# A change to a kernel

A Trainium2 kernel in raw Bass for eight cores. Each change is traced through the code before it is run; then its result is given, and at the end why.

## The reference

~~~python
import numpy as np
import jax
import jax.numpy as jnp
def _softmax(x, axis=-1):
    return jax.nn.softmax(x, axis=axis)
def _gelu(x):
    return jax.nn.gelu(x, approximate=True)
def _silu(x):
    return jax.nn.silu(x)
def _sigmoid(x):
    return jax.nn.sigmoid(x)
def _layernorm(x, axis=-1, eps=1e-5):
    m = jnp.mean(x, axis=axis, keepdims=True)
    v = jnp.var(x, axis=axis, keepdims=True)
    return (x - m) / jnp.sqrt(v + eps)
def _scatter_add(tgt, idx, src, axis=0):
    return tgt.at[idx].add(src)
def _segment_sum(src, seg, n):
    return jax.ops.segment_sum(src, seg, n)
kernel_name = 'mk_prb_d1_jaxref_2048_d7b596'
def setup_inputs(seed: int = 0):
    np.random.seed(seed)
    _w = jnp.asarray
    def _L0_attn_setup():
        import jax, jax.numpy as jnp
        import numpy as np
        B, S, D = (2, 2048, 2048)
        N_HEADS, N_KV_HEADS = (16, 4)
        HEAD_DIM = D // N_HEADS
        def _apply_rope(xh, positions):
            Dh = xh.shape[-1]
            half = Dh // 2
            freqs = 1.0 / 10000.0 ** (jnp.arange(half, dtype=jnp.float32) / half)
            angles = positions[:, None].astype(jnp.float32) * freqs[None, :]
            cos, sin = (jnp.cos(angles), jnp.sin(angles))
            xp = xh.reshape(*xh.shape[:-1], half, 2)
            x0, x1 = (xp[..., 0], xp[..., 1])
            r0 = x0 * cos - x1 * sin
            r1 = x0 * sin + x1 * cos
            return jnp.stack([r0, r1], axis=-1).reshape(xh.shape)
        key = jax.random.key(seed)
        ks = jax.random.split(key, 5)
        x = jax.random.normal(ks[0], (B, S, D), dtype=jnp.float32)
        W_q = jax.random.normal(ks[1], (D, D), dtype=jnp.float32) * 0.02
        W_k = jax.random.normal(ks[2], (D, N_KV_HEADS * HEAD_DIM), dtype=jnp.float32) * 0.02
        W_v = jax.random.normal(ks[3], (D, N_KV_HEADS * HEAD_DIM), dtype=jnp.float32) * 0.02
        W_o = jax.random.normal(ks[4], (D, D), dtype=jnp.float32) * 0.02
        return {'x': x, 'W_q': W_q, 'W_k': W_k, 'W_v': W_v, 'W_o': W_o}
    _L0_attn_in = _L0_attn_setup()
    def _L0_ffn_setup():
        import jax, jax.numpy as jnp
        import numpy as np
        HIDDEN = 2048
        INTER = 8192
        B, S = (4, 1024)
        def _qmatmul(x, w_int8, scale):
            y = jnp.einsum('bsh,ho->bso', x, w_int8.astype(x.dtype))
            return y * scale
        key = jax.random.key(seed)
        ks = jax.random.split(key, 7)
        x = jax.random.normal(ks[0], (B, S, HIDDEN), dtype=jnp.float32)
        w_gate = jax.random.randint(ks[1], (HIDDEN, INTER), -128, 128, dtype=jnp.int32).astype(jnp.int8)
        w_up = jax.random.randint(ks[2], (HIDDEN, INTER), -128, 128, dtype=jnp.int32).astype(jnp.int8)
        w_down = jax.random.randint(ks[3], (INTER, HIDDEN), -128, 128, dtype=jnp.int32).astype(jnp.int8)
        s_gate = jax.random.uniform(ks[4], (INTER,), dtype=jnp.float32) * 0.02 + 0.001
        s_up = jax.random.uniform(ks[5], (INTER,), dtype=jnp.float32) * 0.02 + 0.001
        s_down = jax.random.uniform(ks[6], (HIDDEN,), dtype=jnp.float32) * 0.02 + 0.001
        return {'x': x, 'w_gate': w_gate, 'w_up': w_up, 'w_down': w_down, 's_gate': s_gate, 's_up': s_up, 's_down': s_down}
    _L0_ffn_in = _L0_ffn_setup()
    _d = {
        "L0_attn_x": _L0_attn_in["x"],
        "L0_attn_W_q": _L0_attn_in["W_q"],
        "L0_attn_W_k": _L0_attn_in["W_k"],
        "L0_attn_W_v": _L0_attn_in["W_v"],
        "L0_attn_W_o": _L0_attn_in["W_o"],
        "L0_ffn_w_gate": _L0_ffn_in["w_gate"],
        "L0_ffn_w_up": _L0_ffn_in["w_up"],
        "L0_ffn_w_down": _L0_ffn_in["w_down"],
        "L0_ffn_s_gate": _L0_ffn_in["s_gate"],
        "L0_ffn_s_up": _L0_ffn_in["s_up"],
        "L0_ffn_s_down": _L0_ffn_in["s_down"],
    }
    _x0 = _d["L0_attn_x"]
    _d["L0_attn_x"] = jax.random.normal(jax.random.fold_in(jax.random.key(seed), 1), (8, 2048, 2048), dtype=_x0.dtype)
    del _x0
    return _d
def reference(L0_attn_x, L0_attn_W_q, L0_attn_W_k, L0_attn_W_v, L0_attn_W_o, L0_ffn_w_gate, L0_ffn_w_up, L0_ffn_w_down, L0_ffn_s_gate, L0_ffn_s_up, L0_ffn_s_down):
    def _L0_attn_ref(x, W_q, W_k, W_v, W_o):
        import jax, jax.numpy as jnp
        import numpy as np
        B, S, D = (2, 2048, 2048)
        N_HEADS, N_KV_HEADS = (16, 4)
        HEAD_DIM = D // N_HEADS
        def _apply_rope(xh, positions):
            Dh = xh.shape[-1]
            half = Dh // 2
            freqs = 1.0 / 10000.0 ** (jnp.arange(half, dtype=jnp.float32) / half)
            angles = positions[:, None].astype(jnp.float32) * freqs[None, :]
            cos, sin = (jnp.cos(angles), jnp.sin(angles))
            xp = xh.reshape(*xh.shape[:-1], half, 2)
            x0, x1 = (xp[..., 0], xp[..., 1])
            r0 = x0 * cos - x1 * sin
            r1 = x0 * sin + x1 * cos
            return jnp.stack([r0, r1], axis=-1).reshape(xh.shape)
        b, s, d = x.shape
        positions = jnp.arange(s)
        rep = N_HEADS // N_KV_HEADS
        Q = (x @ W_q).reshape(b, s, N_HEADS, HEAD_DIM).transpose(0, 2, 1, 3)
        K = (x @ W_k).reshape(b, s, N_KV_HEADS, HEAD_DIM).transpose(0, 2, 1, 3)
        V = (x @ W_v).reshape(b, s, N_KV_HEADS, HEAD_DIM).transpose(0, 2, 1, 3)
        Qr = _apply_rope(Q, positions)
        K_rep = jnp.tile(K, (1, rep, 1, 1))
        V_rep = jnp.tile(V, (1, rep, 1, 1))
        Kr = _apply_rope(K_rep, positions)
        scores = jnp.einsum('bhqd,bhkd->bhqk', Qr, Kr) / HEAD_DIM ** 0.5
        weights = jax.nn.softmax(scores, axis=-1)
        out = jnp.einsum('bhqk,bhkd->bhqd', weights, V_rep)
        out = out.transpose(0, 2, 1, 3).reshape(b, s, d)
        return out @ W_o
    def _L0_ffn_ref(x, w_gate, w_up, w_down, s_gate, s_up, s_down):
        import jax, jax.numpy as jnp
        import numpy as np
        HIDDEN = 2048
        INTER = 8192
        B, S = (4, 1024)
        def _qmatmul(x, w_int8, scale):
            y = jnp.einsum('bsh,ho->bso', x, w_int8.astype(x.dtype))
            return y * scale
        gate = jax.nn.silu(_qmatmul(x, w_gate, s_gate))
        up = _qmatmul(x, w_up, s_up)
        fuse = gate * up
        return _qmatmul(fuse, w_down, s_down)
    x = L0_attn_x
    xn = _layernorm(x, axis=-1)
    x = x + _L0_attn_ref(xn, L0_attn_W_q, L0_attn_W_k, L0_attn_W_v, L0_attn_W_o) + _L0_ffn_ref(xn, L0_ffn_w_gate, L0_ffn_w_up, L0_ffn_w_down, L0_ffn_s_gate, L0_ffn_s_up, L0_ffn_s_down)
    return x
~~~

## The kernel

This version passes the check below. Parts that the changes do not touch are left out, as marked.

~~~python
import contextlib
import math
import numpy as np
import concourse.bass as bass
import concourse.mybir as mybir
from concourse.bass_utils import run_bass_kernel_spmd
F32 = mybir.dt.float32
BF16 = mybir.dt.bfloat16
I8 = mybir.dt.int8
AF = mybir.ActivationFunctionType
ALU = mybir.AluOpType
AX = mybir.AxisListType
S = 2048
D = 2048
H = 16
G = 4
DC = 16
HB = 8
NT = 4
TS = 512
IC = 64
NP = 2
RING = 7
WO_RING = 6
CH = 4
UNITS = 96
LEAD = 80
LAST = 87 * 56 - 28
STEPS = 263
NEG_CBOUND = -1.02 / (2.0 * math.sqrt(128.0))
INV_SQRT_HD = 1.0 / math.sqrt(128.0)
W11, W22, WS2, WS5, WS6, WS7, WS1 = range(7)
X11, X22, XP1, XM3, XM4, XP6, XP7 = range(7)
class Sem:
    def __init__(self, h):
        self.h = h
        self.n = 0
def build_program():
    nc = bass.Bass("TRN2", target_bir_lowering=False)
    dt = nc.dram_tensor
    x_nat = dt("x_nat", [S, D], F32, kind="ExternalInput").ap()
    xTd = dt("xT", [D, S], F32, kind="ExternalInput").ap()
    wqd = dt("wq", [H, 128, DC, 128], F32, kind="ExternalInput").ap()
    wkd = dt("wk", [G, 128, DC, 128], F32, kind="ExternalInput").ap()
    wvd = dt("wv", [128, DC, 512], F32, kind="ExternalInput").ap()
    wod = dt("wo", [DC, 128, DC, 128], F32, kind="ExternalInput").ap()
    wgd = dt("wg8", [IC // 2, 128, 6, HB, 128], I8, kind="ExternalInput").ap()
    wud = dt("wu8", [IC // 2, 128, 6, HB, 128], I8, kind="ExternalInput").ap()
    wdd = dt("wd8", [CH * HB, 128, 6, HB, 128], I8, kind="ExternalInput").ap()
    sgd = dt("sg", [128, IC], F32, kind="ExternalInput").ap()
    sud = dt("su", [128, IC], F32, kind="ExternalInput").ap()
    sdd = dt("sd", [128, DC], F32, kind="ExternalInput").ap()
    cosd = dt("cosT", [128, S], F32, kind="ExternalInput").ap()
    sind = dt("sinT", [128, S], F32, kind="ExternalInput").ap()
    idd = dt("ident", [128, 128], F32, kind="ExternalInput").ap()
    outd = dt("outT", [D, S], F32, kind="ExternalOutput").ap()
# ... lines 57 to 63 left out
    def wait(eng, *tokens):
        for tok in tokens:
            if tok is None:
                continue
            sem, val = tok
            if val > 0 and waited[eng].get(id(sem), 0) < val:
                waited[eng][id(sem)] = val
                streams[eng].append(lambda e, h=sem.h, v=val: e.wait_ge(h, v))
    stack = contextlib.ExitStack()
    with stack:
        mksem = lambda name: Sem(stack.enter_context(nc.semaphore(name)))
        done_by = {"t": mksem("s_t"), "v": mksem("s_v"), "s": mksem("s_s"), "g": mksem("s_g")}
        def op(eng, build):
            sem = done_by[eng]
            sem.n += 1
            streams[eng].append(lambda e, b=build, h=sem.h: b(e).then_inc(h, 1))
            return (sem, sem.n)
        def dma(eng, lane, build):
            lane.n += 16
            streams[eng].append(lambda e, b=build, h=lane.h: b(e).then_inc(h, 16))
            return (lane, lane.n)
        def mm(out, lhsT, rhs, start, stop):
            streams["t"].append(lambda t, o=out, l=lhsT, r=rhs, a=start, z=stop: t.matmul(
                o, l, r, start=a, stop=z, skip_group_check=True))
        def mm_last(out, lhsT, rhs, start, stop):
            return op("t", lambda t, o=out, l=lhsT, r=rhs, a=start, z=stop: t.matmul(
                o, l, r, start=a, stop=z, skip_group_check=True))
        top = [nc.sbuf_base + 31 & ~31]
        def place(name, shape, dtype, offset=None):
            size = 4 if dtype == F32 else 2
            for n in shape[1:]:
                size *= n
            if offset is None:
                offset = top[0]
                top[0] += size + 31 & ~31
            return nc.alloc_sbuf_tensor_at(name, shape, dtype, offset=offset)
        def region(size):
            at = top[0]
            top[0] += size
            return at
        KB = 1024
# ... lines 105 to 124 left out
        wv_sb = place("wv_sb", [128, DC, 512], BF16, a_r[0] + 48 * KB)
        xn = [place("xn%d" % i, [128, DC, TS], BF16, a_r[1] + 16 * KB * i) for i in range(NT)]
        cos_sb = [place("cos_sb%d" % i, [128, TS], F32, a_kv + 4 * KB * i) for i in range(NT)]
        sin_sb = [place("sin_sb%d" % i, [128, TS], F32, a_kv + 4 * KB * i + 2 * KB) for i in range(NT)]
# ... lines 129 to 135 left out
        def small(name, shape, dtype=F32):
            size = 4 if dtype == F32 else 2
            for n in shape[1:]:
                size *= n
            at[0] += size + 31 & ~31
            assert at[0] <= a_et + 16 * KB
            return place(name, shape, dtype, at[0] - (size + 31 & ~31))
# ... lines 143 to 175 left out
        ps_s = stack.enter_context(nc.psum_tensor("ps_s", [128, 2, 512], F32))
        ps_av = stack.enter_context(nc.psum_tensor("ps_av", [128, 512], F32))
        ps_m = stack.enter_context(nc.psum_tensor("ps_m", [128, 512], F32))
# ... lines 179 to 199 left out
            def __init__(self, sources, first, gates):
                self.sources, self.first, self.gates = sources, first, gates
                self.loaded, self.used = [], []
            def request(self, n):
                while len(self.loaded) <= min(n, len(self.sources) - 1):
                    k = len(self.loaded)
                    i = (self.first + k) % RING
                    wait("g", *([self.used[k - RING]] if k >= RING else self.gates[i]))
                    self.loaded.append(dma("g", l_ring[i], lambda g, d=ring[i], s=self.sources[k]: g.dma_start(
                        d[:], s)))
            def take(self, n):
                wait("t", self.loaded[n])
                return ring[(self.first + n) % RING]
            def release(self, n, done):
                assert n == len(self.used)
                self.used.append(done)
                self.request(n + RING)
# ... lines 217 to 227 left out
        def set_of(u):
            return u % 2
        def on_vector(u):
            kinds = [kind for kind, i in units[max(u - 2, 0):u + 1]]
            return u == 1 or "down" in kinds[:-1] or kinds[-2:] == ["up", "down"]
        def load_operands(u, k):
            s, (kind, i) = set_of(u), units[u]
            first = 2 if k == CROSS else 0
            src = quarters[kind][i][:, first:first + 2]
            wait("g", w_free[s][k])
            w_ready[s][k] = dma("g", l_w[s][k], lambda g: g.dma_start(wab[s][:, 2 * k:2 * k + 2], src))
        def add_operands(u, k):
            s, (kind, i) = set_of(u), units[u]
            first = 4 if k == CROSS else 2
            src = quarters[kind][i][:, first:first + 2]
            wait("g", w_ready[s][k])
            w_ready[s][k] = dma("g", l_w[s][k], lambda g: g.dma_start(
                wab[s][:, 2 * k:2 * k + 2], src, accum_op=ALU.add))
            if k == CROSS:
                w_ready[s][SUM5] = w_ready[s][CROSS]
# ... lines 248 to 274 left out
        x_loaded = [None] * 16
        def load_x(i):
            wait("y", x_free[i % 4])
            x_loaded[i] = dma("y", l_x[i % 4], lambda y, b=i % 4, r=i * 128: y.dma_start(
                x_t[b][:], x_nat[r:r + 128, :]))
# ... lines 280 to 282 left out
        def load_cs(t):
            dma("y", l_cs[t], lambda y: y.dma_start(cos_sb[t][:], cosd[:, t * TS:t * TS + TS]))
            cs_loaded[t] = dma("y", l_cs[t], lambda y: y.dma_start(sin_sb[t][:], sind[:, t * TS:t * TS + TS]))
# ... lines 286 to 297 left out
        def ln_stats(i):
            p, q = i // 2 % 2, i % 2
            wait("v", x_loaded[i], st6_free[q], nmr_free[p])
            for c in range(4):
                last = op("v", lambda v, b=i % 4, cc=c, qq=i % 2: v.bn_stats(
                    st6[qq][:, cc, :], x_t[b][:, cc * 512:cc * 512 + 512]))
            wait("v", last)
            st6_free[q] = op("v", lambda v, pp=p, qq=q: v.bn_aggr(mv[pp][:, qq, :], st6[qq][:]))
            return st6_free[q]
# ... lines 307 to 319 left out
        def ln_apply(i, scale_ready):
            p, q = i // 2 % 2, i % 2
            wait("s", scale_ready, x_loaded[i], rows_free[i % 4])
            rows_ready[i] = op("s", lambda s: s.activation(
                xn_tm[i % 4][:], x_t[i % 4][:], AF.Identity,
                bias=nmr[p][:, q:q + 1], scale=rstd[p][:, q:q + 1]))
            x_free[i % 4] = rows_ready[i]
        def ln_transpose(i, halves):
            t, sub = i // 4, i % 4
            wait("t", rows_ready[i])
            for half in range(2):
                b = t_turn[0] % 2
                t_turn[0] += 1
                wait("t", t_free[b])
                for k in range(8):
                    done = op("t", lambda t_, bb=b, kk=k, d=half * 8 + k, q=i % 4: t_.transpose(
                        ps_t[bb][:, kk, :], xn_tm[q][:, d * 128:d * 128 + 128], ident[:]))
                eng = halves[half]
                wait(eng, done)
                dst = xn[t][:, half * 8:half * 8 + 8, sub * 128:sub * 128 + 128]
                if eng == "v":
                    t_free[b] = op("v", lambda v, d=dst, bb=b: v.tensor_copy(d, ps_t[bb][:]))
                else:
                    t_free[b] = op("s", lambda s, d=dst, bb=b: s.activation(d, ps_t[bb][:], AF.Copy))
                cols_ready[i][half] = t_free[b]
            rows_free[i % 4] = done
            if i % 4 == 3 and t >= NP:
                for a in range(4):
                    wait("y", *cols_ready[4 * t + a])
                spilled[t - NP] = dma("y", l_spill[t - NP], lambda y: y.dma_start(xscr[t - NP], xn[t][:]))
        spilled = [None, None]
        m_free = [None]
        av_free = [None]
        s_free = [None, None]
        with contextlib.ExitStack() as pro:
            ps_t = [pro.enter_context(nc.psum_tensor("ps_t%d" % i, [128, 8, 128], BF16)) for i in range(2)]
            ps_k = [pro.enter_context(nc.psum_tensor("ps_k%d" % i, [128, 512], F32)) for i in range(2)]
# ... lines 357 to 363 left out
            behind = []
            def norms(left):
                while len(behind) > left:
                    squared, k, dst, within = behind.pop(0)
                    wait("t", squared, m_free[0])
                    summed = mm_last(ps_m[:], within[:], sqb[k][:], True, True)
                    sq_free[k] = summed
                    wait("v", summed)
                    m_free[0] = op("v", lambda v, d=dst: v.reduce_max(d, ps_m[:], axis=AX.X))
            def rotated(n, t, dst, biggest, between=()):
                w = proj.take(n)
                b, r = b_turn[0] % 3, b_turn[0] % 2
                b_turn[0] += 1
                bank = banks[b]
                wait("t", *bank_free[b])
                for a in range(4 * t, 4 * t + 4):
                    wait("t", *cols_ready[a])
                for d in range(DC - 1):
                    mm(bank[:], w[:, d, :], xn[t][:, d, :], d == 0, False)
                done = mm_last(bank[:], w[:, DC - 1, :], xn[t][:, DC - 1, :], False, True)
                norms(1)
                for f in between:
                    f()
                wait("v", done, cs_loaded[t], rp_free[r])
                op("v", lambda v: v.tensor_mul(rpa[r][:], bank[:], cos_sb[t][:]))
                op("v", lambda v: v.tensor_mul(rpb[r][0:64, :], bank[64:128, :], sin_sb[t][0:64, :]))
                freed = op("v", lambda v: v.tensor_mul(rpb[r][64:128, :], bank[0:64, :], sin_sb[t][64:128, :]))
                if n < G:
                    wait("s", freed, sq_free[r])
                    squared = op("s", lambda s: s.activation(sqb[r][:], bank[:], AF.Square))
                    behind.append((squared, r, biggest, ones))
                else:
                    k, at_ = (n * NT + t) // 2 % 2, t % 2 * 64
                    wait("s", freed, sq_free[k])
                    op("s", lambda s: s.activation(sqb[k][at_:at_ + 64, :], bank[0:64, :], AF.Square))
                    squared = op("s", lambda s: s.activation(squ[k][at_:at_ + 64, :], bank[64:128, :], AF.Square))
                bank_free[b] = (squared,)
                wait("g", freed, st_free[r])
                rp_free[r] = op("g", lambda g: g.tensor_add(kst[r][:], rpa[r][:], rpb[r][:]))
                if n >= G and t % 2:
                    wait("g", squared)
                    both = op("g", lambda g: g.tensor_add(sqb[k][:], sqb[k][:], squ[k][:]))
                    behind.append((both, k, biggest, halves))
                wait("y", rp_free[r])
                st_free[r] = dma("y", l_kst[r], lambda y: y.dma_start(dst, kst[r][:]))
                return done
            def v_rows(t, sub, between=()):
                vb, tc = sub % 2, 4 * t + sub
                wait("t", wv_loaded, s_free[vb])
                for d in range(DC - 1):
                    mm(ps_s[:, vb, :], xn[t][:, d, sub * 128:sub * 128 + 128], wv_sb[:, d, :], d == 0, False)
                done = mm_last(ps_s[:, vb, :], xn[t][:, DC - 1, sub * 128:sub * 128 + 128],
                               wv_sb[:, DC - 1, :], False, True)
                norms(1)
                wait("s", done, vs_free[sub])
                s_free[vb] = op("s", lambda s: s.activation(vst[sub][:], ps_s[:, vb, :], AF.Copy))
                wait("y", s_free[vb])
                vs_free[sub] = dma("y", l_vst[sub], lambda y: y.dma_start(
# ... lines 422 to 424 left out
                return done
            def keys(t, g, between=()):
                done = rotated(g, t, kscr[g][:, t * TS:t * TS + TS], kmaxs[:, g, t:t + 1], between)
                if t == NT - 1:
                    proj.release(g, done)
                return done
            seen = {}
            def look(i):
                def run():
                    seen[i] = ln_stats(i)
                return run
            def rows(i):
                def run():
                    ln_apply(i, ln_scale(i // 2 % 2, i % 2, 1, seen[i]))
                    if 8 <= i < 12:
                        load_x(i + 4)
                return run
            def cols(i):
                return lambda: ln_transpose(i, ("s", "v"))
            for i in range(4):
                stats = ln_stats(i)
                ln_apply(i, ln_scale(i // 2 % 2, i % 2, 1, stats))
                load_x(i + 4)
                if i == 0:
                    load_cs(0)
                if i:
                    ln_transpose(i - 1, ("s", "s") if i < 3 else ("v", "v"))
            ln_transpose(3, ("s", "v"))
            load_cs(1)
            look(4)()
            rows(4)()
            keys(0, 0)
            wait("g", x_loaded[5])
            wv_loaded = dma("g", l_wv, lambda g: g.dma_start(wv_sb[:], wvd))
            keys(0, 1, [cols(4), look(5)])
            keys(0, 2, [rows(5), look(6)])
            keys(0, 3, [cols(5), rows(6), look(7)])
            rows(7)()
            cols(6)()
            cols(7)()
            for dst, src in ((sg_sb, sgd), (su_sb, sud), (sd_sb, sdd)):
                scales = dma("y", l_const, lambda y, d=dst, s=src: y.dma_start(d[:], s))
            groups = [(keys, 1, k) for k in range(4)] + [(v_rows, t, k) for t in (0, 1) for k in range(4)]
            groups += [(what, t, k) for t in (2, 3) for what in (keys, v_rows) for k in range(4)]
            beside = {4: [look(8)], 5: [rows(8), look(9)], 6: [cols(8), rows(9), look(10)],
                      7: [cols(9), rows(10), look(11)], 8: [cols(10), rows(11), look(12)],
                      9: [cols(11), rows(12), look(13)], 10: [rows(13), look(14)], 11: [cols(12), rows(14), look(15)],
                      12: [cols(13), rows(15)], 13: [cols(14)], 14: [cols(15)]}
            for n, (what, t, k) in enumerate(groups):
                v_last = what(t, k, beside.get(n, ()))
                if n < 2:
                    load_x(2 * n + 8)
                    load_x(2 * n + 9)
                if n in (8, 13):
                    load_cs(2 + n // 13)
                if n == 13:
                    wait("g", x_loaded[15])
                    proj.request(RING - 1)
            wait("v", scales)
            op("v", lambda v: v.tensor_scalar_mul(sgh[:], sg_sb[:], 0.5))
            wait("v", (done_by["v"], done_by["v"].n))
            scale_tables = op("v", lambda v: v.tensor_mul(sgu[:], sgh[:], su_sb[:]))
            wait("v", scale_tables)
            wait("s", scales)
            pair_rows = (rows_ready[15], rows_free[3], v_last)
            wait("s", *pair_rows)
            wait("v", *pair_rows)
            X = xop
            xop_ready = []
            sums = [(XP1, xn[0], 0, xn[1], HB, ALU.add), (XM3, xn[1], 0, xn[1], HB, ALU.subtract),
                    (XM4, xn[0], HB, xn[0], 0, ALU.subtract), (XP6, xn[0], 0, xn[1], 0, ALU.add),
                    (XP7, xn[0], HB, xn[1], HB, ALU.add)]
            for h in range(H):
                for t in range(NT):
                    done = rotated(G + h, t, qscr[h, t], qmax2[:, h % G, h // G, t // 2:t // 2 + 1])
                proj.release(G + h, done)
                if h == 0:
                    xop_ready.append(op("s", lambda s: s.activation(X[:, X11], xn[0][:, 0:HB, :], AF.Copy)))
                    xop_ready.append(op("s", lambda s: s.activation(X[:, X22], xn[1][:, HB:DC, :], AF.Copy)))
                if h % 2 and sums:
                    slot, one, d1, two, d2, how = sums.pop(0)
                    xop_ready.append(op("v", lambda v, s=slot, a=one, i=d1, b=two, k=d2, f=how: v.tensor_tensor(
                        X[:, s], a[:, i:i + HB, :], b[:, k:k + HB, :], f)))
                if h == 10:
                    op("s", lambda s: s.activation(spare[:, 1:2], isq_sb[:], AF.Exp))
                if h == 10:
                    w_free[0][:2] = proj.used[13:15]
                    load_operands(0, PLAIN)
                    load_operands(0, CROSS)
                if h == 11:
                    w_free[0][SUM67] = proj.used[15]
                    load_operands(0, SUM67)
                    add_operands(0, CROSS)
                if h == 12:
                    w_free[0][DIFF] = proj.used[16]
                    sum_operands(0, DIFF)
                    add_operands(0, SUM67)
                if h == 14:
                    w_free[1][:2] = proj.used[17:19]
                    load_operands(1, PLAIN)
                    load_operands(1, CROSS)
                init = dma("y", l_init, lambda y, d=h * 128: y.dma_start(outd[d:d + 128, :], xTd[d:d + 128, :]))
            w_free[1][2:] = [proj.used[19]] * 2
            pro_free = [[t_free[0]], [t_free[1]], list(bank_free[0]), list(bank_free[1])]
            av_free[0] = bank_free[2][0]
            def finish_norms():
                norms(0)
                wait("v", m_free[0])
                for t in range(2):
                    for k in (0, 64):
                        last = op("v", lambda v, a=64 * t, t=t, k=k: v.tensor_copy(
                            qmaxs[k:k + 64, :, :, t::2], qmax2[a:a + 64]))
                wait("v", last)
                kmax_ready = op("v", lambda v: v.reduce_max(kmax[:], kmaxs[:], axis=AX.X))
                wait("v", kmax_ready)
                for g in range(G):
                    bias_ready = op("v", lambda v, g=g: v.tensor_scalar(
                        bias[:, g], qmaxs[:, g], kmax[:, g:g + 1], NEG_CBOUND, ALU.add, ALU.mult))
                wait("s", bias_ready)
                wait("g", bias_ready)
        ps_f = [stack.enter_context(nc.psum_tensor("ps_f%d" % i, [128, 512], F32)) for i in range(4)]
# ... lines 546 to 549 left out
        def take_ost():
            b = ost_turn[0] % 3
            ost_turn[0] += 1
            return b
        def add_to_output(p, dc, b, cols, written):
            wait("g", written, out_last.get((p, dc), init))
            t0 = 2 * p * TS
            out_last[p, dc] = ost_free[b] = dma("g", l_out[b], lambda g: g.dma_start(
                outd[dc * 128:dc * 128 + 128, t0 + cols.start * TS:t0 + cols.stop * TS].rearrange(
                    "q (t s) -> q t s", s=TS), ost[b][:, cols], accum_op=ALU.add))
        th_free = [None] * 4
        roles = [0, 1, 2, 3]
# ... lines 562 to 566 left out
        def ffn(p, x_ready, att_ready, hooks):
# ... lines 568 to 576 left out
            def request_wo(n):
                i = n % WO_RING
                wait("g", wo_used[n - WO_RING] if n >= WO_RING else wo_gates[i // 2])
                wo_loaded.append(dma("g", l_wo[i], lambda g, f=wod[n ^ 1]: g.dma_start(wo_sb[i][:], f)))
            def project(j):
                if (p, j) == (NP - 1, HB - 1):
# ... lines 583 to 588 left out
                for n in (2 * j, 2 * j + 1):
                    dc = n ^ 1
                    b = staged.pop(dc)
                    plain = (p, n) == (NP - 1, DC - 1)
                    if plain:
# ... lines 594 to 597 left out
                    for tile in range(2):
                        bank, free = wo_banks[(2 * n + tile) % 4]
                        wait("t", wo_loaded[n], *free, *att_ready[tile])
                        for k in range(DC):
                            how = (bank, w[:, k, :], att[tile][k // HB][:, k % HB, :], k == 0, k == DC - 1)
                            if k < DC - 1:
                                mm(*how)
                                yield
                        done = mm_last(*how)
                        while later:
                            later.pop(0)()
                        wait("v", done, ost_written[dc, tile])
                        added = op("v", lambda v, b=b, t=tile, k=bank: v.tensor_add(
                            ost[b][:, t, :], ost[b][:, t, :], k))
                        free[:] = [added]
                        if plain:
                            wait("y", added)
                            dma("y", l_final, lambda y, b=b, t=tile: y.dma_start(
                                outd[dc * 128:dc * 128 + 128, (2 * p + t) * TS:(2 * p + t + 1) * TS], ost[b][:, t]))
                        if n == DC - 1 and tile == 0:
                            kv_free[:] = [[done], [done]]
                        if tile == 0:
                            yield
                    wo_used.append(done)
                    if n + 4 < DC:
                        request_wo(n + 4)
                    if not plain:
                        add_to_output(p, dc, b, slice(0, 2), added)
                    if n in hooks:
                        hooks[n](done)
                    yield
                wo_done[0] = done
            def product(u, slot, piece, x, bank, start, stop, needs):
                w = wab[set_of(u)]
                X = fop if units[u][0] == "down" else xop
                wait("t", w_ready[set_of(u)][piece], *needs, *([fop_ready[x]] if X is fop else x_ready[x]))
                for d in range(HB - 1):
                    mm(ps_f[bank][:], w[:, slot, d, :], X[:, x, d, :], start and d == 0, False)
                    yield
                done = mm_last(ps_f[bank][:], w[:, slot, HB - 1, :], X[:, x, HB - 1, :], False, stop)
                due, later[:] = later[:], []
                for f in due:
                    f()
                return done
            def on_u(build):
                wait("v", u_last[0])
                u_last[0] = op("v", build)
                return u_last[0]
            def gate_result(ic, k, src, ready, freed):
                def squash():
                    wait("s", ready, th_free[k])
                    tanh = op("s", lambda s: s.activation(
                        th[k][:], src[:], AF.Tanh, scale=sgh[:, ic:ic + 1]))
                    def close():
                        wait("v", ready, tanh)
                        th_ready[k] = op("v", lambda v: v.scalar_tensor_tensor(
                            th[k][:], th[k][:], 1.0, src[:], ALU.add, ALU.mult))
                        freed(th_ready[k])
                    later.append(close)
                if k in (0, 3):
                    later.append(squash)
                else:
                    squash()
            def up_result(ic, k, src, ready, freed):
                i = ic // 2 % HB
                wait("v", ready, th_ready[k], fop_read[0])
                slot = {0: X11, 1: XP6, 2: XM4, 3: X22}[k]
                th_free[k] = op("v", lambda v: v.scalar_tensor_tensor(
                    fop[:, slot, i, :], src[:], sgu[:, ic:ic + 1], th[k][:], ALU.mult, ALU.mult))
                fop_ready[slot] = th_free[k]
                freed(th_free[k])
                def combine(dst, one, two, how):
                    wait("v", fop_ready[one], fop_ready[two])
                    fop_ready[dst] = op("v", lambda v: v.tensor_tensor(
                        fop[:, dst, i, :], fop[:, one, i, :], fop[:, two, i, :], how))
                if k == 1:
                    combine(XM3, XP6, X22, ALU.subtract)
                if k == 2:
                    combine(XP7, XM4, X22, ALU.add)
                if k == 0:
                    combine(XP1, X11, X22, ALU.add)
                    combine(XP6, XP6, X11, ALU.add)
                    combine(XM4, XM4, X11, ALU.subtract)
            def down_result(j, k, src, ready, freed):
                dc, tile = 2 * (j % HB) + k // 2, k % 2
                def scale():
                    b = staged[dc] = staged[dc] if dc in staged else take_ost()
                    wait("s", ready, ost_free[b])
                    written = op("s", lambda s: s.activation(
                        ost[b][:, tile, :], src[:], AF.Identity, scale=sd_sb[:, dc:dc + 1]))
                    freed(written)
                    if j // HB == CH - 1:
                        ost_written[dc, tile] = written
                    elif tile == 0:
                        del staged[dc]
                        later.append(lambda: add_to_output(p, dc, b, slice(0, 2), written))
                later.append(scale)
            def result(u, k, bank, ready, freed):
                kind, i = units[u]
                if kind == "down":
                    down_result(i, k, ps_f[bank], ready, freed)
                else:
                    (gate_result if kind == "gate" else up_result)(2 * i + k // 2, k, ps_f[bank], ready, freed)
            def from_u(u, k, bank, sign, done):
                wait("v", done, u_last[0])
                c = op("v", lambda v: v.tensor_tensor(ps_f[bank][:], ps_f[bank][:], U[:], sign))
                def freed(tok):
                    f_free[bank] = [tok]
                result(u, k, bank, c, freed)
            def to_u(u, k, bank, done):
                take = lambda v: v.tensor_sub(U[:], U[:], ps_f[bank][:])
                def freed(tok):
                    f_free[bank] = [tok if units[u][0] == "down" else on_u(take)]
                if units[u][0] == "down":
                    wait("v", done)
                    done = on_u(take)
                result(u, k, bank, done, freed)
            def adds(u, k):
                if u < NP * UNITS and not on_vector(u):
                    add_operands(u, k)
            def sums(u, k):
                if u < NP * UNITS and (k == DIFF or on_vector(u)):
                    sum_operands(u, k)
            def loads(u, k):
                if u < NP * UNITS and not (k == SUM67 and on_vector(u)):
                    load_operands(u, k)
            for u in range(p * UNITS, p * UNITS + UNITS):
# ... lines 725 to 729 left out
                wait("s", done, m3_free[0])
                copied = op("s", lambda s, b=A: s.activation(m3[:], ps_f[b][:], AF.Copy))
                yield
                done = yield from product(u, WS2, CROSS, X11, B, True, False, f_free[B])
                wait("v", done, copied)
                m2_read = m3_free[0] = on_u(lambda v, a=B: v.tensor_add(U[:], m3[:], ps_f[a][:]))
# ... lines 736 to 742 left out
                m1_read = on_u(lambda v, c=C: v.tensor_add(U[:], U[:], ps_f[c][:]))
                sums(u + 1, DIFF)
                yield
                done = yield from product(u, WS6, SUM67, XP6, Dk, True, True, f_free[Dk])
# ... lines 747 to 751 left out
                adds(u + 1, SUM67)
                sums(u + 1, SUM67)
                yield
                done = yield from product(u, WS5, SUM5, X22, A, False, True, [copied])
                free[CROSS] = m5_done = done
                loads(u + 2, CROSS)
                to_u(u, 1, A, done)
                sums(u + 1, CROSS)
                yield
                done = yield from product(u, W22, PLAIN, XM4, B, False, True, [m2_read])
                free[PLAIN] = done
                loads(u + 2, PLAIN)
                to_u(u, 2, B, done)
                sums(u + 1, SUM5)
                yield
                done = yield from product(u, WS7, SUM67, XP7, C, True, True, [m1_read])
                free[SUM67] = done
                loads(u + 2, SUM67)
                if kind == "down" and i % HB == HB - 1:
                    fop_read[0] = done
                if last_up:
# ... lines 773 to 775 left out
                yield
                if kind == "down" and i // HB == CH - 1:
                    yield from project(i % HB)
        kv_free = [[], []]
# ... lines 780 to 785 left out
        def attention(p):
            kv_ready = [None] * G
            qr_ready = [None, None]
            def load_kv(g):
                b = g % 2
                wait("y", *kv_free[b])
                dma("y", l_kv[b], lambda y: y.dma_start(kr[b][:], kscr[g]))
                kv_ready[g] = dma("y", l_kv[b], lambda y: y.dma_start(vt[b][:], vscr[:, g]))
            def load_qr(j):
                g, r, t = j // 8, j % 8 // 2, 2 * p + j % 2
                wait("y", qr_free[j % 2])
                qr_ready[j % 2] = dma("y", l_qr[j % 2], lambda y: y.dma_start(qr[j % 2][:], qscr[r * G + g, t]))
# ... lines 798 to 800 left out
            ahead = None
            closing = None
            def weigh():
                j, i, e = ahead
                g, k = j // 8, (8 * j + i) % 4
                b = g % 2
                wait("t", e)
                if i == 0:
                    wait("t", av_free[0])
                mm(ps_av[:], vt[b][:, 2 * i, :], expT[:, k, 0:TS], i == 0, False)
                done = mm_last(ps_av[:], vt[b][:, 2 * i + 1, :], expT[:, k, TS:2 * TS], False, i == 7)
                exp_used[k].append(done)
                kv_free[b] = [done]
                return done
            def evacuate(av_done):
                wait("s", av_done, avs_free[0])
                av_free[0] = op("s", lambda s: s.activation(av_sb[:], ps_av[:], AF.Copy))
                return av_free[0]
            def fold(acc, summed):
                wait("g", summed)
                return op("g", lambda g: g.tensor_add(acc[:, 0:TS], acc[:, 0:TS], acc[:, TS:]))
            def shift(c):
                acc = c["acc"]
                wait("s", c["sum"])
                c["sum"] = op("s", lambda s: s.activation(acc[0:64, TS:], acc[64:128, 0:TS], AF.Copy))
            def split(c):
                acc = c["acc"]
                wait("g", c["sum"])
                f = op("g", lambda g: g.tensor_add(acc[0:64, 0:TS], acc[0:64, 0:TS], acc[0:64, TS:]))
                wait("g", f, hl_free[0])
                f = op("g", lambda g: g.tensor_copy(hl[0:64, :], acc[0:64, 0:TS]))
                wait("g", f)
                c["low"] = acc_free[c["j"] % 2] = op("g", lambda g: g.tensor_sub(
                    lo[0:64, :], acc[0:64, 0:TS], hl[0:64, :]))
            def lower(c):
                wait("s", c["low"], hl_free[0])
                c["parts"] = op("s", lambda s: s.activation(hl[64:128, :], lo[0:64, :], AF.Copy))
            def total(c):
                wait("t", c["parts"], m_free[0])
                hl_free[0] = mm_last(ps_m[:], ones[:], hl[:], True, True)
                invert(c, 0)
            def invert(c, half):
                wait("v", hl_free[0])
                cols = slice(half * 256, half * 256 + 256)
                c["inverse"] = op("v", lambda v: v.reciprocal(ps_m[:, cols], ps_m[:, cols]))
            def normalise(c):
                j = c["j"]
                h, t = j % 8 // 2 * G + j // 8, 2 * p + j % 2
                wait("v", c["av"], c["inverse"], ao_free[j % 2])
                avs_free[0] = m_free[0] = op("v", lambda v: v.tensor_mul(ao[j % 2][:], av_sb[:], ps_m[:]))
                wait("y", avs_free[0])
                ao_free[j % 2] = dma("y", l_ao[j % 2], lambda y: y.dma_start(ascr[t, :, h, :], ao[j % 2][:]))
            ending = {1: shift, 2: split, 3: lower, 4: total, 5: lambda c: invert(c, 1), 6: normalise}
            for j in range(32):
                g, r, t = j // 8, j % 8 // 2, 2 * p + j % 2
                q, b = qr[j % 2], g % 2
                acc, summed = (acc_0, acc_1)[j % 2], None
                for i in range(8):
                    k = (8 * j + i) % 4
                    wait("t", *s_free)
                    wait("t", qr_ready[j % 2], kv_ready[g])
                    mm(ps_s[:, 0, :], kr[b][:, 256 * i:256 * i + 128], q[:], True, True)
                    done = mm_last(ps_s[:, 1, :], kr[b][:, 256 * i + 128:256 * i + 256], q[:], True, True)
                    wait("s", done, *exp_used[k])
                    e = op("s", lambda s, kk=k, gg=g, rr=r, tt=t: s.activation(
                        expT[:, kk, :], ps_s[:], AF.Exp, bias=bias[:, gg, rr, tt:tt + 1], scale=isq_sb[:]))
                    s_free[:] = [e]
                    exp_used[k] = []
                    if i == 7:
                        qr_free[j % 2] = done
                    if i == 0 and j + 1 < 32:
                        load_qr(j + 1)
                    if closing is not None and i in ending:
                        ending[i](closing)
                    if i == 0:
                        first_e = e
                    else:
                        eng = "v" if i < 3 else "g"
                        wait(eng, e, *((first_e, acc_free[j % 2]) if i == 1 else (summed,)))
                        one = expT[:, (k + 3) % 4, :] if i == 1 else acc[:]
                        summed = op(eng, lambda x, d=acc, o=one, kk=k: x.tensor_add(d[:], o, expT[:, kk, :]))
                        exp_used[k].append(summed)
                        if i == 1:
                            exp_used[(k + 3) % 4].append(summed)
                    if i == 7:
                        summed = fold(acc, summed)
                    if ahead is not None:
                        av_done = weigh()
                        if ahead[1] == 7:
                            closing = dict(pending, av=evacuate(av_done))
                    if i == 2 and j % 8 == 0 and g + 1 < G:
                        load_kv(g + 1)
                    ahead = (j, i, e)
                    if i == 7:
                        pending = dict(sum=summed, j=j, acc=acc)
                    yield
            closing = dict(pending, av=evacuate(weigh()))
            yield
            for i in sorted(ending):
                ending[i](closing)
                yield
        last_pool = (done_by["g"], done_by["g"].n)
        spills = [(l, l.n) for l in l_spill]
        stores = [(l, l.n) for l in (*l_kst, *l_vst)] + spills
        last_t = (done_by["t"], done_by["t"].n)
        wait("y", (done_by["v"], done_by["v"].n), *stores)
        x_ready = {slot: xop_ready for slot in range(7)}
        for p in range(NP):
            att_steps = attention(p)
            next(att_steps)
            n_mm = n_step = 0
            att_ready = [[], []]
            hooks = {}
            if p + 1 < NP:
                next_ready = {}
                def load_raw(slot, src):
                    def load(used):
                        wait("y", x_read[0], *spilled)
                        next_ready[slot] = [dma("y", l_xop[slot], lambda y: y.dma_start(xop[:, slot], src))]
                    return load
                def combine(used, dst, one, two, how):
                    wait("v", used, *next_ready[one], *next_ready[two])
                    next_ready[dst] = [op("v", lambda v: v.tensor_tensor(xop[:, dst], xop[:, one], xop[:, two], how))]
                def combined(*whats):
                    def run(used):
                        for what in whats:
                            combine(used, *what)
                    return run
                hooks = {1: load_raw(X22, xscr[1, :, HB:DC]), 2: load_raw(X11, xscr[0, :, 0:HB]),
                         4: load_raw(XM3, xscr[1, :, 0:HB]), 6: load_raw(XM4, xscr[0, :, HB:DC]),
                         11: combined((XP1, X11, X22, ALU.add)),
                         13: combined((XP6, X11, XM3, ALU.add), (XM3, XM3, X22, ALU.subtract)),
                         15: combined((XP7, XM4, X22, ALU.add), (XM4, XM4, X11, ALU.subtract))}
            for _ in ffn(p, x_ready, att_ready, hooks):
                n_mm += 1
                if p == 0 and n_mm == HB:
                    finish_norms()
                    wait("s", last_pool, *stores)
                    wait("v", last_pool, last_t, *spills)
                while n_step < min(STEPS, STEPS * (n_mm - LEAD) // (LAST - LEAD)):
                    next(att_steps)
                    n_step += 1
                if n_step == STEPS and not att_ready[0]:
                    for (bank, free), tok in zip(wo_banks, (s_free[0], s_free[0], av_free[0], m_free[0])):
                        free[:] = [tok]
                    wait("y", *[(done_by[e], done_by[e].n) for e in "tvsg"], *[(l, l.n) for l in l_ao])
                    for tile in range(2):
                        for half in range(2):
                            dma("y", l_att[tile], lambda y, d=att[tile][half],
                                f=ascr[2 * p + tile, :, half * HB:half * HB + HB]: y.dma_start(d[:], f))
                        att_ready[tile].append((l_att[tile], l_att[tile].n))
            if p + 1 < NP:
                x_ready = next_ready
                s_free[:] = [free[0] for bank, free in wo_banks[:2]]
                av_free[0], m_free[0] = wo_banks[2][1][0], wo_banks[3][1][0]
                wait("s", wo_done[0])
                wait("v", wo_done[0])
        for lane in (*l_out, l_final):
            wait("y", (lane, lane.n))
        with nc.Block() as block_:
            @block_.tensor
            def _(t):
                for f in streams["t"]:
                    f(t)
            @block_.vector
            def _(v):
                for f in streams["v"]:
                    f(v)
            @block_.scalar
            def _(s):
                for f in streams["s"]:
                    f(s)
            @block_.gpsimd
            def _(g):
                for f in streams["g"]:
                    f(g)
            @block_.sync
            def _(y):
                for f in streams["y"]:
                    f(y)
# ... lines 981 to 993 left out
    def quarters(w):
        w = w.transpose(0, 4, 1, 2, 3, 5)
        return np.ascontiguousarray(np.stack(
            [w[:, :, a, b] for a, b in ((0, 0), (1, 1), (1, 0), (0, 1), (1, 1), (0, 0))], axis=2))
# ... lines 998 to 1013 left out
def kernel(L0_attn_x, L0_attn_W_q, L0_attn_W_k, L0_attn_W_v, L0_attn_W_o,
# ... lines 1015 to 1026 left out
    for c in range(8):
        m = dict(shared)
        m["x_nat"] = np.ascontiguousarray(x[c])
        m["xT"] = np.ascontiguousarray(x[c].T)
        in_maps.append(m)
    res = run_bass_kernel_spmd(nc, in_maps, core_ids=list(range(8)))
    out = np.stack([np.asarray(res.results[c]["outT"]).T for c in range(8)], axis=0)
    return np.ascontiguousarray(out.astype(np.float32))
~~~

## The check

Each version is built for the chip and then run in the instruction-level simulator with its race detector on. The run must end, and the outputs must be finite and agree with the reference within bounds. A version can fail by a data race, a semaphore race, a deadlock, NaN or inf, wrong values, a read of memory that it has not written, or a refusal by the build. The simulator fills memory that was never written with NaN and refuses most reads of bytes that still belong to an earlier tile.

## Change 1, to the kernel above

~~~diff
--- before.py
+++ after.py
@@ -26,7 +26,7 @@
 UNITS = 96
 LEAD = 80
 LAST = 87 * 56 - 28
-STEPS = 263
+STEPS = 265
 NEG_CBOUND = -1.02 / (2.0 * math.sqrt(128.0))
 INV_SQRT_HD = 1.0 / math.sqrt(128.0)
 W11, W22, WS2, WS5, WS6, WS7, WS1 = range(7)
@@ -456,12 +456,16 @@
             keys(0, 0)
             wait("g", x_loaded[5])
             wv_loaded = dma("g", l_wv, lambda g: g.dma_start(wv_sb[:], wvd))
-            keys(0, 1, [cols(4), look(5)])
-            keys(0, 2, [rows(5), look(6)])
-            keys(0, 3, [cols(5), rows(6), look(7)])
-            rows(7)()
-            cols(6)()
-            cols(7)()
+            keys(0, 1, [cols(4)])
+            for i in (5, 6, 7):
+                look(i)()
+                rows(i)()
+            keys(0, 2)
+            keys(0, 3)
+            for i in (5, 6, 7):
+                cols(i)()
+            load_x(8)
+            load_x(9)
             for dst, src in ((sg_sb, sgd), (su_sb, sud), (sd_sb, sdd)):
                 scales = dma("y", l_const, lambda y, d=dst, s=src: y.dma_start(d[:], s))
             groups = [(keys, 1, k) for k in range(4)] + [(v_rows, t, k) for t in (0, 1) for k in range(4)]
@@ -473,8 +477,7 @@
             for n, (what, t, k) in enumerate(groups):
                 v_last = what(t, k, beside.get(n, ()))
                 if n < 2:
-                    load_x(2 * n + 8)
-                    load_x(2 * n + 9)
+                    load_x(n + 10)
                 if n in (8, 13):
                     load_cs(2 + n // 13)
                 if n == 13:
@@ -494,17 +497,21 @@
             sums = [(XP1, xn[0], 0, xn[1], HB, ALU.add), (XM3, xn[1], 0, xn[1], HB, ALU.subtract),
                     (XM4, xn[0], HB, xn[0], 0, ALU.subtract), (XP6, xn[0], 0, xn[1], 0, ALU.add),
                     (XP7, xn[0], HB, xn[1], HB, ALU.add)]
+            copies = [(slot, src, i) for slot, src in ((X11, xn[0][:, 0:HB, :]), (X22, xn[1][:, HB:DC, :]))
+                      for i in range(0, HB, 2)]
+            sums = [(slot, one, d1 + i, two, d2 + i, i, how) for slot, one, d1, two, d2, how in sums for i in (0, HB // 2)]
             for h in range(H):
                 for t in range(NT):
                     done = rotated(G + h, t, qscr[h, t], qmax2[:, h % G, h // G, t // 2:t // 2 + 1])
+                    if copies:
+                        slot, src, i = copies.pop(0)
+                        xop_ready.append(op("s", lambda s, k=slot, f=src, i=i: s.activation(
+                            X[:, k, i:i + 2, :], f[:, i:i + 2, :], AF.Copy)))
                 proj.release(G + h, done)
-                if h == 0:
-                    xop_ready.append(op("s", lambda s: s.activation(X[:, X11], xn[0][:, 0:HB, :], AF.Copy)))
-                    xop_ready.append(op("s", lambda s: s.activation(X[:, X22], xn[1][:, HB:DC, :], AF.Copy)))
-                if h % 2 and sums:
-                    slot, one, d1, two, d2, how = sums.pop(0)
-                    xop_ready.append(op("v", lambda v, s=slot, a=one, i=d1, b=two, k=d2, f=how: v.tensor_tensor(
-                        X[:, s], a[:, i:i + HB, :], b[:, k:k + HB, :], f)))
+                if h and sums:
+                    slot, one, d1, two, d2, i, how = sums.pop(0)
+                    xop_ready.append(op("v", lambda v, s=slot, a=one, j=d1, b=two, k=d2, i=i, f=how: v.tensor_tensor(
+                        X[:, s, i:i + HB // 2, :], a[:, j:j + HB // 2, :], b[:, k:k + HB // 2, :], f)))
                 if h == 10:
                     op("s", lambda s: s.activation(spare[:, 1:2], isq_sb[:], AF.Exp))
                 if h == 10:
@@ -839,9 +846,9 @@
                 wait("t", c["parts"], m_free[0])
                 hl_free[0] = mm_last(ps_m[:], ones[:], hl[:], True, True)
                 invert(c, 0)
-            def invert(c, half):
+            def invert(c, quarter):
                 wait("v", hl_free[0])
-                cols = slice(half * 256, half * 256 + 256)
+                cols = slice(quarter * 128, quarter * 128 + 128)
                 c["inverse"] = op("v", lambda v: v.reciprocal(ps_m[:, cols], ps_m[:, cols]))
             def normalise(c):
                 j = c["j"]
@@ -850,7 +857,8 @@
                 avs_free[0] = m_free[0] = op("v", lambda v: v.tensor_mul(ao[j % 2][:], av_sb[:], ps_m[:]))
                 wait("y", avs_free[0])
                 ao_free[j % 2] = dma("y", l_ao[j % 2], lambda y: y.dma_start(ascr[t, :, h, :], ao[j % 2][:]))
-            ending = {1: shift, 2: split, 3: lower, 4: total, 5: lambda c: invert(c, 1), 6: normalise}
+            ending = {1: shift, 2: split, 3: lower, 4: total, 5: lambda c: invert(c, 1), 6: lambda c: invert(c, 2),
+                      7: lambda c: invert(c, 3), 0: normalise}
             for j in range(32):
                 g, r, t = j // 8, j % 8 // 2, 2 * p + j % 2
                 q, b = qr[j % 2], g % 2
@@ -896,8 +904,8 @@
                     yield
             closing = dict(pending, av=evacuate(weigh()))
             yield
-            for i in sorted(ending):
-                ending[i](closing)
+            for end in ending.values():
+                end(closing)
                 yield
         last_pool = (done_by["g"], done_by["g"].n)
         spills = [(l, l.n) for l in l_spill]
@@ -933,8 +941,10 @@
                          15: combined((XP7, XM4, X22, ALU.add), (XM4, XM4, X11, ALU.subtract))}
             for _ in ffn(p, x_ready, att_ready, hooks):
                 n_mm += 1
+                if p == 0 and n_mm == 3 * HB:
+                    finish_norms()
                 if p == 0 and n_mm == HB:
-                    finish_norms()
+                    norms(1)
                     wait("s", last_pool, *stores)
                     wait("v", last_pool, last_t, *spills)
                 while n_step < min(STEPS, STEPS * (n_mm - LEAD) // (LAST - LEAD)):
~~~

### Trace

1. The diff, hunk by hunk.
 - `STEPS` 263 → 265: number of `next(att_steps)` calls per pass.
 - Prologue: `look`/`rows` of 5, 6, 7 move before `keys(0, 2)`; `cols` of 5, 6, 7 move after `keys(0, 3)`; `load_x(8)`, `load_x(9)` move ahead of the group loop. Touches `x_t`, `xn_tm`, `st6`, `mv`, `nmr`, `ps_t`, `xn[1]`, the `l_x` lanes.
 - Group loop: `load_x(n + 10)` for n = 0, 1.
 - `copies` and `sums`: X11 and X22 copied in pieces of two rows of HB; five sums split in halves. Touches `xop`, `xn[0]`, `xn[1]`, `xop_ready`.
 - `invert` by quarters of 128 columns of `ps_m`.
 - `ending`: keys 1 to 7, then 0 for `normalise`; tail loop runs `ending.values()`.
 - `finish_norms()` moves from n_mm == 8 to n_mm == 24; `norms(1)` takes its place at 8.

2. STEPS. The attention generator has 32·8 = 256 yields in the loop, one after the last `evacuate(weigh())`, and one per ending: formerly 256 + 1 + 6 = 263, now 256 + 1 + 8 = 265. The initial `next(att_steps)` must consume one more yield, which has to stand among the three lines left out before `ahead = None`, since the passing version's 263 needs it too. At n_mm = LAST, `STEPS * (LAST - LEAD) // (LAST - LEAD)` = 265. The count agrees.

3. Prologue order. Do rows 5 to 7 overwrite row buffers still being transposed? `ln_apply` waits `rows_free[i % 4]`; slots 1, 2, 3 were given tokens by `ln_transpose(1)`, `(2)`, `(3)`, all emitted earlier. `cols(5..7)` later wait `rows_ready[i]`. The relative order look5, rows5, look6, rows6, look7, rows7 is the order of the former code, so `st6`, `mv` and `nmr` slots turn over in the same sequence. For `nmr[p][:, q]` of i = 5, 6, 7 the previous reader is the Scalar activation of i = 1, 2, 3; the Vector evacuation in `cols(4)` waited on transposes that waited on `rows_ready[4]`, a later Scalar token. `ln_scale` is left out, but that chain orders the reads. `keys(0, 2)` and `keys(0, 3)` need only `cols_ready[0..3]`.

4. Loads. `load_x(8)` waits `x_free[0]` = rows_ready[4], `load_x(9)` waits rows_ready[5], then n = 0 loads 10 and n = 1 loads 11, waiting rows 6 and 7. All of 8 to 11 are loaded once, each before its `look`. `rows(8..11)` load 12 to 15 as before. Each `l_x` lane's previous increment was waited by Scalar before `x_free`, so no two DMAs share an open count.

5. `copies`: 2 slots × i in (0, 2, 4, 6) = 8 entries, one per (h, t), gone after h = 1, t = 3. First trip: slot X11, `X[:, k, 0:2, :]` from `f[:, 0:2, :]` of `xn[0][:, 0:HB, :]`; last: X22, rows 6:8 of `xn[1][:, HB:DC, :]`. All defaults are bound in the lambda. Is the earlier start of X11 safe? `wait("s", *pair_rows)` stands before the loop and holds `v_last`, a TensorE token after every `cols_ready` wait, so the reads of `xn` are ordered.

6. `sums`: 10 entries, h = 1 to 10. Entry 1: XP1, d1 = 0, d2 = 8, rows 0:4; entry 2: rows 4:8 from `xn[0]` 4:8 and `xn[1]` 12:16. Entry 10 at h = 10: XP7, `xn[0]` 12:16 + `xn[1]` 12:16. All are emitted within the head loop, in which `rotated` still reads `xn`, and all tokens go into `xop_ready`, which `product` waits for. Both inputs start at partition 0, so in the same quadrant, which the Trainium skill's VectorE page asks for. Closed.

7. `norms(1)` at 8. At the loop's exit `behind` can hold 2 entries (norms(1), then append). One is summed at n_mm 8 and the last at 24. Does anything use `ps_m` or `bias` between? Attention starts when `STEPS * (n_mm - LEAD) // (LAST - LEAD)` is positive, after 24, so neither is touched. Between 8 and 24 Vector writes `U`, while the last `sqb` is still to be read; whether `U` shares bytes with `sqb` is in lines left out, so this is not decided here.

8. `invert` quarters: i = 4 calls quarter 0, i = 5, 6, 7 quarters 1, 2, 3: columns 0:128, 128:256, 256:384, 384:512. All 512 are covered. `c["inverse"]` ends as the token of quarter 3, and the counter of one engine in order covers the earlier ones. For this, `normalise` must run after i = 7.

9. `ending[0]`, run by hand. In the loop `if closing is not None and i in ending` comes before `weigh()`, and `closing` is reassigned after it, when `ahead[1] == 7`, that is at i = 0.
 - j = 0: `closing` is None.
 - j = 1, i = 0: None, no ending; then closing = job 0. i = 1 to 7: shift to quarter 3 of job 0.
 - j = 2, i = 0: `normalise` of job 0, sets `avs_free` and `m_free`; then `evacuate` of job 1 waits that `avs_free`. In order.
 - j = 17, i = 0: `normalise` of job 15, then closing = job 16. In order.

10. Last trip: j = 31, i = 0: `normalise` of job 29, then closing = job 30. i = 1 to 7: shift, split, lower, total and the quarters of job 30. The loop ends; there is no j = 32. Next line: `closing = dict(pending, av=evacuate(weigh()))`, with pending of job 31. Does anything normalise job 30 before this rebinding? The tail `for end in ending.values(): end(closing)` runs all eight endings on the new `closing`, job 31 only. Job 30 is dropped. Formerly key 6 was `normalise`, reached at (31, 6), so job 30 was complete before the rebinding.

11. Consequence. Job 30 has h = 30 % 8 // 2 * 4 + 30 // 8 = 3·4 + 3 = 15 and t = 2p. Its `dma_start(ascr[t, :, h, :], ao[0][:])` is never emitted, in either pass. `ascr[0, :, 15]` and `ascr[2, :, 15]` have no other writer among the printed lines. The load into `att[tile][half]` with half = 1 takes heads 8:16, so `att[0][1][:, 7, :]` receives NaN fill. In `project`, k = 15 multiplies `att[0][1][:, 7, :]` into every output dc of tile 0.

12. Does an order break earlier? `evacuate` for job 31 overwrites `av_sb` after the `avs_free` of job 29; nobody reads job 30's data, and job 30's own write is the `av_free` that `weigh` of job 31 waits for at i = 0, so no access conflicts there. `total` of job 31 writes `ps_m` with `m_free` of job 29, while quarter 3 of job 30 ran on Vector. Between them are about five steps of some 18 yields each, over one 56-yield unit, whose TensorE products wait on later Vector tokens through `f_free`. That appears ordered.

13. Weighing. The `U` question is undecided and not shown to fail. The dropped `normalise` of job 30 is certain on every schedule: one head of half the query tiles is never stored, and the unwritten scratch enters the output projection. The Trainium skill does not say how a simulator treats this; the scratch fill is NaN, so the forecast is NaN carried through the matmul into the output columns of tiles 0 and 2, with a refusal of the unwritten read as the second possibility.

Verdict before the run: it produces NaN or inf (chance of passing: 4 in 100).

### Result

The version produced NaN or inf.

~~~text
NonfiniteError: a_scr has 65536 nan elements, 12.5%
~~~

## Trying a fix

Steps 9 to 11 of the trace found this fault. The message's 65536 NaN elements are 128 × 512, the one head of job 30; 12.5% is that head among the eight heads of one `ascr[2 * p + tile, :, half * HB:half * HB + HB]` load. The repair must normalise job 30 before `closing` is rebound.

~~~diff
--- before.py
+++ after.py
@@ -903,4 +903,5 @@
                         pending = dict(sum=summed, j=j, acc=acc)
                     yield
+            normalise(closing)
             closing = dict(pending, av=evacuate(weigh()))
             yield
~~~

At the end of the loop `closing` is job 30 with all four quarters inverted, so its head is stored before `evacuate` rewrites `av_sb`, in the same order as at i = 0 of the other jobs. No yield is added, so `STEPS` = 265 still agrees. The store is counted in `l_ao` before the `att` loads wait. The remaining risk is the later `finish_norms()`: a last `sqb` read might share bytes with `U` or `m3`, whose places are not printed. Chance of passing: 77 in 100.

The patched version passed the check.

The pass confirms that the dropped `normalise` of job 30 was the only fault that the check met; the patched version was not run on a chip. The patch cures it with one call per pass and gives up no part of the change. The pass does not show where `U` and `m3` lie relative to `sqb`, and no run tested the move of `finish_norms()` or the prologue hunk alone.

## Why change 1 failed

The deciding rule comes from the code: each job needs one `normalise` before `closing` is rebound. With `normalise` under key 0, a job gets it at i = 0 of the second job after it, and job 30 has no such trip. Job 31 has none either, but the tail loop serves it.

Before the change `6: normalise` ran at (31, 6), ahead of the rebinding.

A chip would be harmed too: the output projection would take whatever that DRAM held for head 15 of tiles 0 and 2.

The trace in hindsight. Step 10 decided it, with step 11 giving h = 15 and t = 2p.

Step 13 is false on the place: "NaN carried through the matmul into the output columns of tiles 0 and 2". The error names `a_scr`, and its count and share fit one `att` half load, so the run likely stopped there in pass 0, before `project` used the data. The step's second possibility, a refusal of the unwritten read, was the nearer one.

Step 2 rested on a yield in left-out lines, step 3 partly on `ln_scale`. Step 7 left open whether `U` shares bytes with `sqb`, and step 12 ended on "appears ordered". The pass of the patched version, which keeps the lines of steps 2, 3 and 7, speaks for those in the simulator only; in it `total` of job 31 waits for the `m_free` of job 30, so it does not speak for step 12.

To carry over. When a pipeline's last stage is moved past the point where the next record takes over, run the final loop trip and the tail by hand, and check that the second-to-last record still gets every stage before it is rebound.
